# A change to a kernel

A Trainium2 kernel in Tile. Each change is traced through the code before it is run; then its result is given, and at the end why.

## The inputs

From the reference program:

~~~python
kernel_name = 'mk_flamingo_gated_d2_seqx_r8_9b3e4b'
~~~

The reference program's inputs, by name, type and shape:

~~~text
x: float32 [16, 128, 256]
ctx_2048: float32 [16, 128, 256]
mask_BxS2_if1: int32 [16, 128]
g_xattn: float32 [2]
g_ffn: float32 [2]
L0_xattn_ln_w: float32 [256]
L0_xattn_ln_b: float32 [256]
L0_xattn_wq: float32 [2048, 256]
L0_xattn_wq_scale: float32 []
L0_xattn_q_in_scale: float32 [256]
L0_xattn_wqx: float32 [2048, 256]
L0_xattn_wqx_scale: float32 []
L0_xattn_qx_in_scale: float32 [256]
L0_xattn_wk: float32 [1024, 256]
L0_xattn_wk_scale: float32 []
L0_xattn_k_in_scale: float32 [256]
L0_xattn_wv: float32 [1024, 256]
L0_xattn_wv_scale: float32 []
L0_xattn_v_in_scale: float32 [256]
L0_xattn_w_kv_x: float32 [2048, 256]
L0_xattn_qln_w: float32 [128]
L0_xattn_qln_b: float32 [128]
L0_xattn_kln_w: float32 [128]
L0_xattn_kln_b: float32 [128]
L0_xattn_qxln_w: float32 [128]
L0_xattn_qxln_b: float32 [128]
L0_xattn_kxln_w: float32 [128]
L0_xattn_kxln_b: float32 [128]
L0_xattn_wproj: float32 [256, 4096]
L0_xattn_proj_w_scale: float32 []
L0_xattn_proj_in_scale: float32 []
L0_xattn_proj_smooth: float32 [4096]
L0_ffn_gate_w: float32 [704, 256]
L0_ffn_up_w: float32 [704, 256]
L0_ffn_down_w: float32 [256, 704]
L0_ffn_gate_s: float32 [704]
L0_ffn_up_s: float32 [704]
L0_ffn_down_s: float32 [256]
L1_xattn_w_q: float32 [256, 256]
L1_xattn_w_k: float32 [64, 256]
L1_xattn_w_v: float32 [64, 256]
L1_xattn_w_o: float32 [256, 256]
L1_xattn_b_o: float32 [256]
L1_ffn_w_gate: float32 [256, 8]
L1_ffn_w1: float32 [8, 256, 1024]
L1_ffn_w2: float32 [8, 1024, 256]
~~~

## The kernel

This version passes the check below.

~~~python
import math
from contextlib import ExitStack
import concourse.bass as bass
import concourse.tile as tile
from concourse import mybir
from concourse.masks import make_identity
from concourse._compat import with_exitstack
F32 = mybir.dt.float32
F32R = mybir.dt.float32r
BF16 = mybir.dt.bfloat16
U16 = mybir.dt.uint16
I32 = mybir.dt.int32
AF = mybir.ActivationFunctionType
ALU = mybir.AluOpType
AX = mybir.AxisListType
P = 128
B = 16
DM = 256
KD = DM // P
EPS = 1e-5
FP8_MAX = 448.0
NEG = -1e30
C_LNW, C_LNB, C_IN, C_QLN, C_SM, C_GS, C_US, NVEC = 0, 2, 4, 12, 20, 52, 58, 64
S_WQ, S_WK, S_WV, S_WQX, S_WP, S_PIN, S_G, NSC = 0, 1, 2, 3, 4, 5, 6, 10
K_Q, K_K, K_V, K_QX = 0, 1, 2, 3
@with_exitstack
def flamingo_kernel(
    ctx: ExitStack,
    tc: tile.TileContext,
    x_in: bass.AP,
    ctxT: bass.AP,
    mask: bass.AP,
    vecs: bass.AP,
    scalars: bass.AP,
    wqT: bass.AP,
    wqxT: bass.AP,
    wkT: bass.AP,
    wvT: bass.AP,
    wkvxT: bass.AP,
    wprojT: bass.AP,
    gateT: bass.AP,
    upT: bass.AP,
    downT: bass.AP,
    down_s: bass.AP,
    aqT: bass.AP,
    akT: bass.AP,
    avT: bass.AP,
    aoT: bass.AP,
    b_o: bass.AP,
    w_gate: bass.AP,
    w1: bass.AP,
    w2: bass.AP,
    out: bass.AP,
):
    nc = tc.nc
    NI = upT.shape[1]
    NE = w_gate.shape[1]
    FF = w1.shape[2]
    CAP = B * P // NE
    NH, NG, HD = 32, 8, 8
    const = ctx.enter_context(tc.tile_pool(name="const", bufs=1))
    small = ctx.enter_context(tc.tile_pool(name="small", bufs=3))
    psum0 = ExitStack()
    psum = psum0.enter_context(tc.tile_pool(name="psum", bufs=2, space=bass.MemoryType.PSUM))
    dram = ctx.enter_context(tc.tile_pool(name="dram", bufs=1, space=bass.MemoryType.DRAM))
    def ps(tag, shape, bufs):
        return psum.tile(shape, F32, tag=tag, name=f"ps_{tag}", bufs=bufs)
    def ps_mm(shape):
        return ps("mm", shape, 2)
    def ps_tr(shape):
        return ps("tr", shape, 2)
    def ps_sc(shape):
        return ps("sc", shape, 2)
    def ps_pv(shape):
        return ps("pv", shape, 1)
    def ps_acc(shape):
        return ps("acc", shape, 1)
    def wait_for(ins, other, reason):
        tc.add_manual_dep(
            ins.ins, other.ins.name,
            mybir.DependencyInfo(mybir.DependencyClass.Sync, mybir.DependencyReason.DATA),
            reason=reason,
        )
    def kpn(ap):
        return ap.rearrange("(k p) n -> p k n", p=P)
    vec = const.tile([P, NVEC], F32, name="vec")
    sc = const.tile([P, NSC], F32, name="sc")
    nc.sync.dma_start(out=vec, in_=vecs)
    nc.sync.dma_start(out=sc, in_=scalars.partition_broadcast(P))
    ident = const.tile([P, P], F32, name="ident")
    make_identity(nc, ident)
    r_in = const.tile([P, 8], F32, name="r_in")
    nc.vector.reciprocal(r_in, vec[:, C_IN : C_IN + 8])
    r_sm = const.tile([P, 32], F32, name="r_sm")
    nc.vector.reciprocal(r_sm, vec[:, C_SM : C_SM + 32])
    tg = const.tile([P, 4], F32, name="tg")
    nc.scalar.activation(tg, sc[:, S_G : S_G + 4], AF.Tanh)
    projsc = const.tile([P, 1], F32, name="projsc")
    nc.vector.tensor_tensor(projsc, sc[:, S_WP : S_WP + 1], sc[:, S_PIN : S_PIN + 1], ALU.mult)
    nc.vector.tensor_tensor(projsc, projsc, tg[:, 0:1], ALU.mult)
    def layer_norm(pool, rows, y=None):
        n = len(rows)
        st = small.tile([P, n, 6], F32, tag="ln_st", name="ln_st")
        mv = small.tile([P, n, 2], F32, tag="ln_mv", name="ln_mv")
        if y is None:
            y = pool.tile([P, n, DM], F32, tag="ln_y", name="ln_y")
        for j, r in enumerate(rows):
            nc.vector.bn_stats(st[:, j, :], r)
            nc.vector.bn_aggr(mv[:, j, :], st[:, j, :])
        v = small.tile([P, n], F32, tag="ln_v", name="ln_v")
        nc.vector.tensor_scalar(v, mv[:, :, 1], EPS, None, ALU.add)
        rstd = rsqrt(small, v, n, "ln", 2)
        for j, r in enumerate(rows):
            nc.vector.tensor_scalar(
                y[:, j, :], r, mv[:, j, 0:1], rstd[:, j : j + 1], ALU.subtract, ALU.mult
            )
        return y
    def transposed(pool, y, n, tag):
        t = pool.tile([P, KD, n * P], F32, tag=tag, name=tag)
        for k in range(KD):
            pt = ps_tr([P, n, P])
            for j in range(n):
                nc.tensor.transpose(pt[:, j, :], y[:, j, k * P : (k + 1) * P], ident)
            nc.any.tensor_copy(t[:, k, :], pt.rearrange("p n t -> p (n t)"))
        return t
    SCALE0 = 1.0 / math.sqrt(P)
    NST = 512
    wsc = const.tile([P, 8], F32, name="wsc")
    for kind in range(4):
        nc.vector.tensor_scalar(
            wsc[:, 2 * kind : 2 * kind + 2], vec[:, C_IN + 2 * kind : C_IN + 2 * kind + 2],
            sc[:, kind : kind + 1], None, ALU.mult,
        )
    hv = const.tile([P, 8], F32, name="hv")
    nc.vector.tensor_copy(hv, vec[:, C_QLN : C_QLN + 8])
    for c in (0, 4):
        nc.vector.tensor_scalar(hv[:, c : c + 2], hv[:, c : c + 2], SCALE0, None, ALU.mult)
    def rsqrt(pool, v, n, tag, bufs):
        r = pool.tile([P, n], F32, tag=f"{tag}_r", name=f"{tag}_r", bufs=bufs)
        a = pool.tile([P, n], F32, tag=f"{tag}_a", name=f"{tag}_a", bufs=bufs)
        nc.scalar.activation(a, v, AF.Ln)
        nc.scalar.activation(r, a, AF.Exp, scale=-0.5)
        nc.vector.tensor_tensor(a, r, r, ALU.mult)
        nc.vector.tensor_tensor(a, a, v, ALU.mult)
        nc.vector.tensor_scalar(a, a, -0.5, 1.5, ALU.mult, ALU.add)
        nc.vector.tensor_tensor(r, r, a, ALU.mult)
        return r
    act_set = nc.scalar.preload_act_table_set("natural_log_exp_and_others")
    tc.keep_in_program_order(act_set)
    def split(st, scale, hi, lo):
        if scale is None:
            nc.scalar.copy(hi, st)
            nc.vector.tensor_tensor(lo, st, hi.bitcast(F32), ALU.subtract)
        else:
            nc.scalar.activation(hi, st, AF.Copy, scale=scale)
            nc.vector.scalar_tensor_tensor(
                lo, st, scale, hi.bitcast(F32), ALU.mult, ALU.subtract
            )
    def center(st, dst):
        nh = NST // P
        sh = st.rearrange("p (h d) -> p h d", d=P)
        mean = small.tile([P, nh], F32, tag="wmean", name="wmean")
        nc.vector.tensor_reduce(mean, sh, AX.X, ALU.add)
        nc.vector.tensor_scalar(mean, mean, 1.0 / P, None, ALU.mult)
        nc.gpsimd.tensor_tensor(
            dst.rearrange("p (h d) -> p h d", d=P), sh,
            mean[:, :, None].to_broadcast([P, nh, P]), ALU.subtract,
        )
    def e4m3(dsts, y, pool):
        n = y.shape[1]
        e = pool.tile([P, n], BF16, tag="e8_e", name="e8_e")
        t = pool.tile([P, n], BF16, tag="e8_t", name="e8_t")
        nc.vector.tensor_scalar(y, y, FP8_MAX, -FP8_MAX, ALU.min, ALU.max)
        nc.vector.tensor_scalar(
            e.bitcast(U16), y.bitcast(U16), 0x7F80, None, ALU.bitwise_and
        )
        nc.vector.tensor_scalar(e, e, 2.0**-6, 24.0, ALU.max, ALU.mult)
        nc.vector.tensor_tensor(t, y, e, ALU.add)
        def last():
            at = 0
            for dst in dsts:
                part = slice(at, at + dst.shape[1])
                nc.gpsimd.tensor_tensor(dst, t[:, part], e[:, part], ALU.subtract)
                at += dst.shape[1]
        return last
    xqx = dram.tile([B, P, KD * P], F32, name="xqx")
    x1 = dram.tile([B, P, DM], F32, name="x1")
    NU = 2 * B
    xp = ctx.enter_context(tc.tile_pool(name="xp", bufs=1, side="right"))
    x = []
    with (
        tc.tile_pool(name="w0", bufs=1, side="right") as wp,
        tc.tile_pool(name="a0", bufs=2, reuse_waits="tile") as ap,
    ):
        wt = {}
        wpr = {}
        def load_split(kind, src, c):
            for k in range(KD):
                st = ap.tile([P, NST], F32, tag="stage", name="stage", bufs=3)
                nc.sync.dma_start(
                    out=st, in_=src[k * P : (k + 1) * P, c * NST : (c + 1) * NST]
                )
                scale = wsc[:, 2 * kind + k : 2 * kind + k + 1]
                if kind != K_V:
                    center(st, st)
                slot = "q" if kind == K_QX else "qkv"[kind]
                hi, lo = (
                    (xp if i and slot != "q" else wp).tile(
                        [P, NST], F32R, tag=f"w{slot}{i}{k}{c}", name=f"w{slot}{i}{k}{c}"
                    )
                    for i in range(2)
                )
                split(st, scale, hi, lo)
                wt[kind, 0, k, c], wt[kind, 1, k, c] = hi, lo
        def load_kvx(c, kv):
            for k in range(KD):
                slot = "kv"[kv]
                t = wp.tile([P, NST], F32, tag=f"w{slot}0{k}{c}", name=f"wx{slot}{k}{c}")
                c0 = kv * 1024 + c * NST
                nc.sync.dma_start(out=t, in_=wkvxT[k * P : (k + 1) * P, c0 : c0 + NST])
                if kv == 0:
                    center(t, t)
                wt["kvx", kv, k, c] = t
        def load_proj(cross, q):
            n = NST // DM
            dst = wp.tile([P, 4, 2, DM], F32R, tag=f"wp{q}", name=f"wp{q}")
            for c in range(0, 4, n):
                h0 = 16 * cross + 4 * q + c
                st = ap.tile([P, n, DM], F32, tag="stage", name="stage", bufs=3)
                nc.sync.dma_start(out=st, in_=kpn(wprojT)[:, h0 : h0 + n, :])
                split(st, None, dst[:, c : c + n, 0, :], dst[:, c : c + n, 1, :])
            wpr[cross, q] = dst
        norms = {}
        def stats(g):
            xg = ap.tile([P, 4, DM], F32, tag="xg", name="xg", bufs=1)
            nc.sync.dma_start(
                out=xg, in_=x_in[4 * g : 4 * g + 4].rearrange("b s d -> s b d")
            )
            mv = small.tile([P, 4, 2], F32, tag="mv0", name="mv0", bufs=2)
            for j in range(4):
                stx = small.tile([P, 6], F32, tag="st0", name="st0")
                nc.vector.bn_stats(stx, xg[:, j, :])
                nc.vector.bn_aggr(mv[:, j, :], stx)
            v1 = small.tile([P, 4], F32, tag="v1", name="v1", bufs=1)
            nc.vector.tensor_scalar(v1, mv[:, :, 1], EPS, None, ALU.add)
            r1 = rsqrt(small, v1, 4, "x1", 1)
            v2 = small.tile([P, 4], F32, tag="v2", name="v2", bufs=1)
            nc.vector.tensor_tensor(v2, r1, r1, ALU.mult)
            nc.vector.tensor_tensor(v2, v2, mv[:, :, 1], ALU.mult)
            nc.vector.tensor_scalar(v2, v2, EPS, None, ALU.add)
            r2 = rsqrt(small, v2, 4, "x2", 1)
            rr = small.tile([P, 4], F32, tag="rr", name="rr", bufs=2)
            nc.vector.tensor_tensor(rr, r1, r2, ALU.mult)
            for j in range(4):
                norms[4 * g + j] = (xg[:, j, :], mv[:, j, 0:1], rr[:, j : j + 1])
        class Unit:
            def __init__(self, u):
                self.b = u % B
                self.cross = u // B
                self.raws = {}
                self.qT = {}
                self.sc = {}
                self.e = {}
                self.eT = {}
                self.pv = {}
                self.cat = {}
                self.pm = {}
            def load(self):
                b = self.b
                if self.cross:
                    cx = ap.tile([P, KD, P], F32, tag="ctx", name="ctx")
                    nc.sync.dma_start(out=cx, in_=kpn(ctxT)[:, :, b * P : (b + 1) * P])
                    xx = ap.tile([P, KD * P], F32R, tag="xx", name="xx")
                    nc.sync.dma_start(out=xx.bitcast(F32), in_=xqx[b])
                    self.kv_lhs = [cx[:, k, :] for k in range(KD)]
                    self.q_lhs = [xx[:, k * P : (k + 1) * P] for k in range(KD)]
            def prep_norm(self):
                if self.cross:
                    return
                xb, mean, rr = norms[self.b]
                xh = ap.tile([P, DM], F32, tag="xh", name="xh")
                nc.vector.tensor_scalar(xh, xb, mean, rr, ALU.subtract, ALU.mult)
                self.xh = xh
            def prep_tr(self):
                if self.cross:
                    return
                lnT = ap.tile([P, KD, P], F32, tag="lnT", name="lnT")
                pt = ps_tr([P, KD, P])
                for k in range(KD):
                    nc.tensor.transpose(pt[:, k, :], self.xh[:, k * P : (k + 1) * P], ident)
                for k in range(KD):
                    nc.vector.tensor_scalar(
                        lnT[:, k, :], pt[:, k, :], vec[:, C_LNW + k : C_LNW + k + 1],
                        vec[:, C_LNB + k : C_LNB + k + 1], ALU.mult, ALU.add,
                    )
                self.lnT = lnT
            def prep_scale(self):
                if self.cross:
                    return
                y = ap.tile([P, 8, P], BF16, tag="in_y", name="in_y", bufs=1)
                nc.gpsimd.tensor_tensor(
                    y.rearrange("p (i k) t -> p i k t", k=KD),
                    self.lnT[:, None, :, :].to_broadcast([P, 4, KD, P]),
                    r_in.rearrange("p (i k) -> p i k", k=KD)[:, :, :, None].to_broadcast(
                        [P, 4, KD, P]
                    ),
                    ALU.mult,
                )
                self.y = y
            def prep_round(self):
                if self.cross:
                    return
                xs = ap.tile([P, 6 * P], F32R, tag="xs", name="xs")
                xx = ap.tile([P, KD * P], F32R, tag="xx", name="xx")
                self.last = e4m3([xs, xx], self.y.rearrange("p i t -> p (i t)"), ap)
                self.xs, self.xx = xs, xx
            def prep_last(self):
                if self.cross:
                    return
                self.last()
                nc.sync.dma_start(out=xqx[self.b], in_=self.xx.bitcast(F32))
                lhs = [
                    [self.xs[:, (2 * kind + k) * P : (2 * kind + k + 1) * P] for k in range(KD)]
                    for kind in range(3)
                ]
                self.q_lhs, self.k_lhs, self.v_lhs = lhs[K_Q], lhs[K_K], lhs[K_V]
            def project(self, blk):
                if self.cross and not 2 <= blk <= 5:
                    kv, c = divmod(blk, 6)
                    ops = [(self.kv_lhs[k], wt["kvx", kv, k, c]) for k in range(KD)]
                else:
                    if 2 <= blk <= 5:
                        kind, c, lhs = (K_QX if self.cross else K_Q), blk - 2, self.q_lhs
                    elif blk < 2:
                        kind, c, lhs = K_K, blk, self.k_lhs
                    else:
                        kind, c, lhs = K_V, blk - 6, self.v_lhs
                    ops = [(lhs[k], wt[kind, i, k, c]) for i in range(2) for k in range(KD)]
                pm = ps_mm([P, 512])
                for i, (l, r) in enumerate(ops):
                    nc.tensor.matmul(pm, l, r, start=(i == 0), stop=(i == len(ops) - 1))
                self.pm[blk] = pm
            def evict(self, blk):
                pm = self.pm.pop(blk)
                if blk >= 6:
                    if blk == 6:
                        self.vt = ap.tile([P, 1024], F32, tag="vt", name="vt")
                    c = blk - 6
                    nc.scalar.copy(self.vt[:, c * 512 : (c + 1) * 512], pm)
                    return
                raw = ap.tile([P, 4, P], F32, tag="raw", name="raw", bufs=9)
                nc.scalar.copy(raw.rearrange("p h d -> p (h d)"), pm)
                self.raws[blk] = raw
            def bn(self, blk):
                if blk >= 6:
                    return
                if blk == 0:
                    self.st = small.tile([P, 24, 6], F32, tag="q_st", name="q_st", bufs=2)
                for j in range(4):
                    nc.vector.bn_stats(self.st[:, 4 * blk + j, :], self.raws[blk][:, j, :])
            def rstd(self):
                st = self.st
                var = small.tile([P, 24], F32, tag="q_var", name="q_var", bufs=1)
                dif = small.tile([P, 24], F32, tag="q_dif", name="q_dif", bufs=1)
                nc.vector.tensor_tensor(dif, st[:, :, 1], st[:, :, 4], ALU.subtract)
                nc.vector.scalar_tensor_tensor(dif, dif, 0.25, dif, ALU.mult, ALU.mult)
                nc.vector.scalar_tensor_tensor(
                    var, st[:, :, 2], P * EPS, st[:, :, 5], ALU.add, ALU.add
                )
                nc.vector.scalar_tensor_tensor(var, var, 1.0 / P, dif, ALU.mult, ALU.add)
                self.r = rsqrt(small, var, 24, "q", 2)
            def mult_q(self, c):
                self.mult(c + 2)
            def heads_q(self, c):
                self.heads(c + 2)
            def mult(self, blk):
                src = self.raws[blk]
                nc.gpsimd.tensor_tensor(
                    src, src, self.r[:, 4 * blk : 4 * blk + 4, None].to_broadcast([P, 4, P]),
                    ALU.mult,
                )
            def heads(self, blk):
                src = self.raws.pop(blk)
                pt = ps_tr([P, 4, P])
                for j in range(4):
                    nc.tensor.transpose(pt[:, j, :], src[:, j, :], ident)
                if blk < 2:
                    if blk == 0:
                        self.kT = ap.tile([P, 8, P], F32, tag="kT", name="kT")
                    dst = self.kT[:, 4 * blk : 4 * blk + 4, :]
                else:
                    dst = ap.tile([P, 4, P], F32, tag="qT", name="qT")
                    self.qT[blk - 2] = dst
                col = (4 if self.cross else 0) + (2 if blk < 2 else 0)
                nc.scalar.activation(
                    dst, pt, AF.Identity, scale=hv[:, col : col + 1], bias=hv[:, col + 1 : col + 2]
                )
            def scores(self, c):
                qT = self.qT.pop(c)
                pscore = ps_sc([P, 4, P])
                for j in range(4):
                    nc.tensor.matmul(
                        pscore[:, j, :], qT[:, j, :], self.kT[:, 2 * c + j // 2, :],
                        start=True, stop=True,
                    )
                self.sc[c] = pscore
            def top(self, c):
                mx = small.tile([P, 4], F32, tag="mx", name="mx")
                nc.vector.tensor_reduce(mx, self.sc[c], AX.X, ALU.max, negate=True)
                self.mx = mx
            def exp(self, c):
                pscore = self.sc.pop(c)
                sums = small.tile([P, 4], F32, tag="sums", name="sums")
                e = ap.tile([P, 4, P], F32, tag="e", name="e", bufs=3)
                for j in range(4):
                    nc.scalar.activation(
                        e[:, j, :], pscore[:, j, :], AF.Exp, bias=self.mx[:, j : j + 1],
                        accum_out=sums[:, j : j + 1],
                    )
                self.e[c] = (e, sums)
            def recip(self, c):
                sums = self.e[c][1]
                nc.vector.reciprocal(sums, sums)
            def divide(self, c):
                e, sums = self.e[c]
                nc.gpsimd.tensor_tensor(
                    e, e, sums[:, :, None].to_broadcast([P, 4, P]), ALU.mult
                )
            def probs(self, c):
                e, _ = self.e.pop(c)
                pt = ps_tr([P, 4, P])
                for j in range(4):
                    nc.tensor.transpose(pt[:, j, :], e[:, j, :], ident)
                eT = ap.tile([P, 4, P], F32, tag="eT", name="eT")
                nc.scalar.copy(eT, pt)
                self.eT[c] = eT
            def values(self, c):
                eT = self.eT.pop(c)
                pv = ps_pv([P, 4, P])
                for g in range(2):
                    gg = 2 * c + g
                    nc.tensor.matmul(
                        pv[:, 2 * g : 2 * g + 2, :], self.vt[:, gg * P : (gg + 1) * P],
                        eT[:, 2 * g : 2 * g + 2, :], start=True, stop=True,
                    )
                self.pv[c] = pv
            def smooth(self, c):
                pv = self.pv.pop(c)
                if c % 2 == 0:
                    self.cy = ap.tile([P, 8, P], BF16, tag="cat_y", name="cat_y")
                h0 = 16 * self.cross + 4 * c
                nc.vector.tensor_tensor(
                    self.cy[:, 4 * (c % 2) : 4 * (c % 2) + 4, :], pv,
                    r_sm[:, h0 : h0 + 4, None].to_broadcast([P, 4, P]), ALU.mult,
                )
            def quant(self, c):
                if c % 2 == 0:
                    return
                cat = ap.tile([P, 8, P], F32R, tag="cat", name="cat")
                self.clast = e4m3(
                    [cat.rearrange("p h s -> p (h s)")],
                    self.cy.rearrange("p h s -> p (h s)"), ap,
                )
                self.cat[c // 2] = cat
            def quant_last(self, c):
                if c % 2 == 1:
                    self.clast()
            def output(self, c):
                if c == 0:
                    self.acc = ps_acc([P, 2 * DM])
                    self.xb = ap.tile([P, DM], F32, tag="xb", name="xb")
                    src = x1[self.b] if self.cross else x_in[self.b]
                    nc.sync.dma_start(out=self.xb, in_=src)
                for j in range(4):
                    h = 4 * c + j
                    nc.tensor.matmul(
                        self.acc, self.cat[c // 2][:, h % 8, :], wpr[self.cross, c][:, j, :, :],
                        start=(h == 0), stop=(h == 15),
                    )
            def residual(self):
                xb = to = self.xb
                if self.cross:
                    if self.b % 2 == 0:
                        slot = f"w{'kv'[self.b // 8]}1{self.b // 4 % 2}{self.b // 2 % 2}"
                        pair = xp.tile([P, 2, DM], F32, tag=slot, name="x")
                        x.extend([pair[:, 0, :], pair[:, 1, :]])
                    to = x[self.b]
                for i in range(2):
                    nc.vector.scalar_tensor_tensor(
                        to, self.acc[:, i * DM : (i + 1) * DM], projsc, xb if i == 0 else to,
                        ALU.mult, ALU.add,
                    )
                if not self.cross:
                    nc.sync.dma_start(out=x1[self.b], in_=xb)
        units = [Unit(u) for u in range(NU)]
        loads = {}
        def at(n, f, *args):
            loads.setdefault(n, []).append((f, args))
        for c in range(2):
            at(-8, load_split, K_K, wkT, c)
            at(-6, load_split, K_Q, wqT, c)
            at(-5, load_split, K_Q, wqT, c + 2)
            at(-4, load_split, K_V, wvT, c)
            at(4 * B - 8 + c, load_kvx, c, 0)
            at(4 * B - 7 + c, load_split, K_QX, wqxT, c)
            at(4 * B - 6 + c, load_split, K_QX, wqxT, c + 2)
            at(4 * B - 4 + c, load_kvx, c, 1)
        for q in range(4):
            at(-2 + q // 2, load_proj, 0, q)
            at(4 * B + 2 + q, load_proj, 1, q)
        def do(n, lag, name, *args):
            m = n - lag
            if 0 <= m < 4 * NU:
                getattr(units[m // 4], name)(m % 4, *args)
        def once(n, step, name, *args):
            m = n - step
            if m % 4 == 0 and 0 <= m // 4 < NU:
                getattr(units[m // 4], name)(*args)
        def front(n, i):
            m = n + 5
            u, step = m // 4, m % 4
            return (units[u], 2 * step + i) if 0 <= u < NU else None
        first, last = -11, 4 * NU + 7
        for n in range(first, last + 1):
            for m in range(0, B, 4):
                if n == 4 * m - 11:
                    stats(m // 4)
            once(n, -8, "load")
            for f, args in loads.get(n, ()):
                f(*args)
            ab = [front(n, i) for i in range(2)]
            do(n, 1, "recip")
            do(n, 4, "quant_last")
            do(n, 1, "divide")
            do(n, 0, "scores")
            do(n, 2, "probs")
            do(n, 0, "top")
            do(n, 0, "exp")
            if ab[0]:
                ab[0][0].project(ab[0][1])
                ab[0][0].evict(ab[0][1])
            once(n, -6, "prep_last")
            do(n, 3, "values")
            do(n, 3, "smooth")
            if ab[0]:
                ab[0][0].bn(ab[0][1])
            once(n, -2, "rstd")
            for blk in range(2):
                once(n, -2, "mult", blk)
                once(n, -1, "heads", blk)
            do(n, -2, "mult_q")
            do(n, -1, "heads_q")
            do(n, 3, "quant")
            if ab[1]:
                ab[1][0].project(ab[1][1])
                ab[1][0].evict(ab[1][1])
                ab[1][0].bn(ab[1][1])
            do(n, 5, "output")
            once(n, 8, "residual")
            once(n, -8, "prep_norm")
            once(n, -8, "prep_tr")
            once(n, -7, "prep_scale")
            once(n, -7, "prep_round")
    G = 4
    NT = G * P
    NIC = (NI + P - 1) // P
    tp = ExitStack()
    wp = tp.enter_context(tc.tile_pool(name="w1", bufs=1, reuse_waits="tile"))
    fp = tp.enter_context(tc.tile_pool(name="f0", bufs=2, reuse_waits="tile"))
    NF = NI // P
    TAIL = NI - NF * P
    assert 2 * TAIL == P and NIC == NF + 1
    wgu = wp.tile([P, KD, 2 * NI], F32, name="wgu")
    us_tail = wp.tile([P, 1], F32, name="us_tail")
    wd = wp.tile([P, NIC, DM], F32, name="wd")
    dsb = wp.tile([P, DM], F32, name="dsb")
    nc.sync.dma_start(out=wgu[:, :, :NI], in_=kpn(gateT))
    nc.sync.dma_start(out=wgu[:, :, NI : NI + TAIL], in_=kpn(upT)[:, :, NF * P :])
    nc.sync.dma_start(out=wgu[:, :, NI + TAIL :], in_=kpn(upT)[:, :, : NF * P])
    nc.scalar.dma_start(out=wd[:, :NF, :], in_=kpn(downT[: NF * P, :]))
    nc.scalar.dma_start(out=wd[TAIL:, NF, :], in_=downT[NF * P :, :])
    nc.scalar.dma_start(out=us_tail[TAIL:, :], in_=vecs[:TAIL, C_US + NF : C_US + NIC])
    nc.scalar.dma_start(out=dsb, in_=down_s.partition_broadcast(P))
    nc.vector.tensor_scalar(dsb, dsb, tg[:, 2:3], None, ALU.mult)
    def gate_up(g):
        y = layer_norm(fp, [x[b] for b in range(g * G, (g + 1) * G)])
        hT = transposed(fp, y, G, "hT")
        hd = fp.tile([P, NIC, NT], F32, tag="hd", name="hd")
        for i in range(NIC):
            pg = ps_mm([P, NT])
            pu = ps_sc([P, NT]) if i < NF else pg
            for dst, c0 in ((pg, i * P), (pu, NI + TAIL + i * P))[: 2 if i < NF else 1]:
                for k in range(KD):
                    nc.tensor.matmul(
                        dst, wgu[:, k, c0 : c0 + P], hT[:, k, :],
                        start=(k == 0), stop=(k == KD - 1),
                    )
            gate = slice(0, P if i < NF else TAIL)
            up = slice(0 if i < NF else TAIL, P)
            us = vec[:, C_US + i : C_US + i + 1] if i < NF else us_tail
            sg = fp.tile([P, NT], F32, tag="sg", name="sg")
            nc.scalar.activation(
                sg[up, :], pg[gate, :], AF.Silu, scale=vec[gate, C_GS + i : C_GS + i + 1]
            )
            nc.vector.scalar_tensor_tensor(
                hd[up, i, :], pu[up, :], us[up, :], sg[up, :], ALU.mult, ALU.mult
            )
        return hd
    def down(b, hd, po):
        j = b % G
        for i in range(NIC):
            up = slice(0 if i < NF else TAIL, P)
            nc.tensor.matmul(
                po, hd[up, i, j * P : (j + 1) * P], wd[up, i, :],
                start=(i == 0), stop=(i == NIC - 1),
            )
        t = fp.tile([P, DM], F32, tag="fo", name="fo")
        nc.vector.tensor_tensor(t, po, dsb, ALU.mult)
        nc.vector.tensor_tensor(x[b], x[b], t, ALU.add)
    cp = ctx.enter_context(
        tc.tile_pool(name="w2", bufs=1, side="right", reuse_waits="tile")
    )
    rp = ctx.enter_context(
        tc.tile_pool(name="r1", bufs=2, side="right", reuse_waits="tile")
    )
    SCALE1 = 1.0 / math.sqrt(HD)
    NQ = NH // NG
    RW = 2 * DM + 2
    NONE = 2 * B * P
    disp = dram.tile([2 * B * P, RW], F32, name="disp")
    out_rows = out.rearrange("b s d -> (b s) d")
    empty = cp.tile([P, RW], F32, name="empty")
    nc.gpsimd.memset(empty, 0.0)
    nc.gpsimd.memset(empty[:, RW - 1 : RW].bitcast(I32), NONE)
    for j in range(B):
        nc.sync.dma_start(out=disp[j * P : (j + 1) * P, :], in_=empty)
    number = cp.tile([P, B], I32, name="number")
    nc.gpsimd.iota(number, pattern=[[P, B]], base=0, channel_multiplier=1)
    wgt = cp.tile([P, KD, NE], F32, name="wgt")
    nc.sync.dma_start(out=wgt, in_=kpn(w_gate))
    ones = cp.tile([P, P], F32, name="ones")
    nc.gpsimd.memset(ones, 1.0)
    before = cp.tile([P, P], F32, name="before")
    nc.gpsimd.affine_select(
        out=before, in_=ones, pattern=[[1, P]], compare_op=ALU.is_gt, fill=0.0,
        base=0, channel_multiplier=-1,
    )
    rank = cp.tile([P, NE], F32, name="rank")
    nc.gpsimd.iota(
        rank, pattern=[[-1, NE]], base=NE, channel_multiplier=0,
        allow_small_or_imprecise_dtypes=True,
    )
    spare = cp.tile([P, B], F32, name="spare")
    nc.gpsimd.iota(
        spare, pattern=[[P, B]], base=B * P, channel_multiplier=1,
        allow_small_or_imprecise_dtypes=True,
    )
    cum = cp.tile([P, NE], F32, name="cum")
    nc.vector.memset(cum, 0.0)
    slot_s = cp.tile([P, B], I32, name="slot_s")
    ROUTES = ((0, 4), (4, 4), (8, 4), (12, 3), (15, 1))
    toks = {}
    scatters, plain = [], []
    def route(b0, G):
        bs = range(b0, b0 + G)
        gsl = slice(b0, b0 + G)
        row = toks.pop(b0)
        y = row[:, :, 0:DM]
        layer_norm(rp, [row[:, j, DM : 2 * DM] for j in range(G)], y)
        yield
        hT = transposed(rp, y, G, "rT")
        yield
        lg = ps("mm", [P, G, NE], 1)
        for j in range(G):
            for k in range(KD):
                nc.tensor.matmul(
                    lg[:, j, :], hT[:, k, j * P : (j + 1) * P], wgt[:, k, :],
                    start=(k == 0), stop=(k == KD - 1),
                )
        yield
        lt = small.tile([P, G, NE], F32, tag="lt", name="lt")
        mx = small.tile([P, G], F32, tag="gmx", name="gmx")
        oh = small.tile([P, G, NE], F32, tag="oh", name="oh")
        ex = small.tile([P, G, NE], F32, tag="ex", name="ex")
        s1 = small.tile([P, G], F32, tag="s1", name="s1")
        shape = [P, G, NE]
        nc.vector.tensor_reduce(mx, lg, AX.X, ALU.max)
        nc.vector.tensor_tensor(lt, lg, mx[:, :, None].to_broadcast(shape), ALU.subtract)
        nc.scalar.activation(ex, lt, AF.Exp)
        nc.vector.tensor_reduce(s1, ex, AX.X, ALU.add)
        nc.vector.reciprocal(s1, s1)
        nc.vector.tensor_scalar(oh, lt, 0.0, None, ALU.is_equal)
        nc.vector.tensor_tensor(oh, oh, rank[:, None, :].to_broadcast(shape), ALU.mult)
        nc.vector.tensor_reduce(mx, oh, AX.X, ALU.max)
        nc.vector.tensor_tensor(oh, oh, mx[:, :, None].to_broadcast(shape), ALU.is_equal)
        prev = small.tile([P, G, NE], F32, tag="prev", name="prev")
        for j in range(G):
            nc.vector.tensor_copy(prev[:, j, :], cum)
            nc.vector.tensor_tensor(cum, cum, oh[:, j, :], ALU.add)
        yield
        pl = ps("mm", [P, G, NE], 1)
        nc.tensor.matmul(pl, before, oh, start=True, stop=False)
        nc.tensor.matmul(pl, ones, prev, start=False, stop=True)
        yield
        loc = small.tile([P, G], F32, tag="loc", name="loc")
        keep = small.tile([P, G], F32, tag="keep", name="keep")
        slot = small.tile([P, G], F32, tag="slot", name="slot")
        nc.vector.tensor_tensor(ex, pl, oh, ALU.mult)
        nc.vector.tensor_reduce(loc, ex, AX.X, ALU.add)
        nc.vector.tensor_scalar(keep, loc, float(CAP), None, ALU.is_lt)
        nc.vector.tensor_scalar(slot, mx, -float(CAP), float(NE * CAP), ALU.mult, ALU.add)
        nc.vector.tensor_tensor(slot, slot, loc, ALU.add)
        nc.vector.tensor_scalar(row[:, :, 2 * DM], s1, tg[:, 3:4], None, ALU.mult)
        nc.vector.tensor_copy(row[:, :, 2 * DM + 1].bitcast(I32), number[:, gsl])
        nc.vector.tensor_tensor(slot, slot, spare[:, gsl], ALU.subtract)
        nc.vector.tensor_tensor(slot, slot, keep, ALU.mult)
        nc.vector.tensor_tensor(slot_s[:, gsl], slot, spare[:, gsl], ALU.add)
        for j, b in enumerate(bs):
            ins = nc.gpsimd.indirect_dma_start(
                out=disp[:],
                out_offset=bass.IndirectOffsetOnAxis(ap=slot_s[:, b : b + 1], axis=0),
                in_=row[:, j, :],
                in_offset=None,
            )
            for other in scatters:
                tc.declare_no_dep(ins.ins, other.ins, reason="rows of different tokens")
            scatters.append(ins)
            plain.append(nc.sync.dma_start(out=out[b], in_=row[:, j, DM : 2 * DM]))
    f1 = ExitStack()
    cq = f1.enter_context(tc.tile_pool(name="a1c", bufs=1, side="right", reuse_waits="tile"))
    gp = f1.enter_context(tc.tile_pool(name="a1f", bufs=2, side="right", reuse_waits="tile"))
    aq = cq.tile([P, KD, DM], F32, name="aq")
    ak = cq.tile([P, KD, DM], F32, name="ak")
    av = cq.tile([P, KD, NG * HD], F32, name="av")
    ao = cq.tile([P, KD, DM], F32, name="ao")
    bo = cq.tile([P, DM], F32, name="bo")
    nc.sync.dma_start(out=aq, in_=kpn(aqT))
    nc.sync.dma_start(out=ak, in_=kpn(akT))
    nc.sync.dma_start(out=av, in_=kpn(avT))
    nc.sync.dma_start(out=ao, in_=kpn(aoT))
    nc.sync.dma_start(out=bo, in_=b_o.partition_broadcast(P))
    identb = cq.tile([P, P], BF16, name="identb")
    nc.vector.tensor_copy(identb, ident)
    causal = cq.tile([P, P], F32, name="causal")
    nc.gpsimd.memset(causal, 0.0)
    nc.gpsimd.affine_select(
        out=causal, in_=causal, pattern=[[-1, P]], compare_op=ALU.is_ge, fill=NEG,
        base=0, channel_multiplier=1,
    )
    hmask = cq.tile([P, NQ], F32, name="hmask")
    nc.vector.memset(hmask, 0.0)
    for q in range(P // 32):
        rows = hmask[32 * q : 32 * q + 32, :]
        nc.gpsimd.memset(rows, 1.0)
        nc.gpsimd.affine_select(
            out=rows, in_=rows, pattern=[[-HD, NQ]], compare_op=ALU.is_ge, fill=0.0,
            base=0, channel_multiplier=1,
        )
        nc.gpsimd.affine_select(
            out=rows, in_=rows, pattern=[[HD, NQ]], compare_op=ALU.is_ge, fill=0.0,
            base=HD - 1, channel_multiplier=-1,
        )
    ones8 = cq.tile([P, NQ, 32], F32, name="ones8")
    vpads = [cq.tile([P, NG, NQ, 32], F32, name=f"vpad{i}") for i in range(2)]
    nc.gpsimd.memset(ones8, 0.0)
    for i in range(NQ):
        nc.gpsimd.memset(ones8[:, i, HD * i : HD * i + HD], 1.0)
    for t in vpads:
        nc.gpsimd.memset(t, 0.0)
    front = {}
    def load(g):
        cT = gp.tile([P, KD, NT], F32, tag="cT", name="cT")
        nc.gpsimd.dma_start(out=cT, in_=kpn(ctxT)[:, :, g * NT : (g + 1) * NT])
        mi = gp.tile([P, NT], I32, tag="mi", name="mi", bufs=1)
        nc.sync.dma_start(
            out=mi, in_=mask[g * NT : (g + 1) * NT].partition_broadcast(P)
        )
        comb = gp.tile([P, G, P], BF16, tag="comb", name="comb")
        pad = gp.tile([P, NT], F32, tag="pad", name="pad", bufs=1)
        nc.vector.tensor_scalar(pad, mi, 0.0, NEG, ALU.is_equal, ALU.mult)
        nc.vector.tensor_tensor(
            comb, pad.rearrange("p (b t) -> p b t", b=G),
            causal[:, None, :].to_broadcast([P, G, P]), ALU.min,
        )
        front[g] = {"cT": cT, "comb": comb}
    def norm(g):
        rows = [x[b] for b in range(g * G, (g + 1) * G)]
        st = small.tile([P, G, 6], F32, tag="ln_st", name="ln_st")
        mv = small.tile([P, G, 2], F32, tag="ln_mv", name="ln_mv")
        v = small.tile([P, G], F32, tag="ln_v", name="ln_v")
        y = gp.tile([P, G, DM], F32, tag="ln_y", name="ln_y", bufs=1)
        for j, r in enumerate(rows):
            nc.vector.bn_stats(st[:, j, :], r)
            nc.vector.bn_aggr(mv[:, j, :], st[:, j, :])
        nc.vector.tensor_scalar(v, mv[:, :, 1], EPS, None, ALU.add)
        rstd = rsqrt(small, v, G, "l1", 2)
        for j, r in enumerate(rows):
            nc.gpsimd.tensor_scalar(
                y[:, j, :], r, mv[:, j, 0:1], rstd[:, j : j + 1], ALU.subtract, ALU.mult
            )
        front[g]["y"] = y
    def turn(g):
        y = front[g]["y"]
        hT = gp.tile([P, KD, NT], F32, tag="hT", name="hT", bufs=1)
        for k in range(KD):
            pt = psum.tile([P, G, P], F32, tag="tr", name="ps_tr", bufs=2)
            for j in range(G):
                nc.tensor.transpose(pt[:, j, :], y[:, j, k * P : (k + 1) * P], ident)
            nc.scalar.copy(hT[:, k, :], pt.rearrange("p n t -> p (n t)"))
        front[g]["hT"] = hT
    def qk(g, i, c):
        f = front[g]
        if c == 0:
            f[i] = gp.tile([P, KD, NT], F32, tag="qk"[i], name="qk"[i] + "T")
        w, src = ((aq, f["hT"]), (ak, f["cT"]))[i]
        pm = psum.tile([P, NT], F32, tag="mm", name="ps_mm")
        for k in range(KD):
            nc.tensor.matmul(
                pm, w[:, k, c * P : (c + 1) * P], src[:, k, :],
                start=(k == 0), stop=(k == KD - 1),
            )
        if i == 0:
            nc.scalar.activation(f[i][:, c, :], pm, AF.Copy, scale=SCALE1)
        else:
            nc.scalar.copy(f[i][:, c, :], pm)
    kbs, vps, es, eTs, oTs, scs, mxs = {}, {}, {}, {}, {}, {}, {}
    def keys(b):
        g, j = divmod(b, G)
        f = front[g]
        tok = slice(j * P, (j + 1) * P)
        kb = ap.tile([P, KD, NQ, P], F32, tag="kb", name="kb")
        for c in range(KD):
            nc.gpsimd.tensor_tensor(
                kb[:, c], f[1][:, c, None, tok].to_broadcast([P, NQ, P]),
                hmask[:, :, None].to_broadcast([P, NQ, P]), ALU.mult,
            )
        pm = psum.tile([P, NG, HD], F32, tag="mm", name="ps_mm")
        for k in range(KD):
            nc.tensor.matmul(
                pm, f["cT"][:, k, tok], av[:, k, :], start=(k == 0), stop=(k == KD - 1)
            )
        vp = vpads[b % 2]
        for i in range(NQ):
            nc.vector.tensor_copy(vp[:, :, i, HD * i : HD * i + HD], pm)
        kbs[b], vps[b] = kb, vp
    def scores(n):
        b, c, p = n // 4, n // 2 % 2, n % 2
        g, j = divmod(b, G)
        f = front[g]
        tok = slice(j * P, (j + 1) * P)
        s = psum.tile([P, 2, NQ, P], F32, tag="sc", name="ps_sc", bufs=2)
        for i in range(2):
            nc.tensor.matmul(
                s[:, i], identb, f["comb"][:, j, None, :].to_broadcast([P, NQ, P]),
                start=True, stop=False,
            )
        with tc.high_priority(offset=100):
            for i in range(2):
                rows = slice(32 * (2 * p + i), 32 * (2 * p + i) + 32)
                nc.tensor.matmul(
                    s[:, i], f[0][rows, c, tok], kbs[b][rows, c], start=False, stop=True
                )
        scs[n] = s
    def top(n):
        mx = small.tile([P, 8], F32, tag="mx8", name="mx8")
        nc.vector.tensor_reduce(
            mx, scs[n].rearrange("p i h t -> p (i h) t"), AX.X, ALU.max, negate=True
        )
        mxs[n] = mx
    def exp(n):
        s, mx = scs.pop(n), mxs.pop(n)
        e = ap.tile([P, 8, P], F32, tag="e", name="e", bufs=3)
        for i in range(8):
            nc.scalar.activation(
                e[:, i, :], s[:, i // NQ, i % NQ, :], AF.Exp, bias=mx[:, i : i + 1]
            )
        es[n] = e
    def probs(n):
        e = es.pop(n)
        eT = ap.tile([P, 2, NQ, P], F32, tag="eT", name="eT", bufs=3)
        for i in range(2):
            pt = psum.tile([P, NQ, P], F32, tag="tr", name="ps_tr", bufs=2)
            for h in range(NQ):
                nc.tensor.transpose(pt[:, h, :], e[:, NQ * i + h, :], ident)
            nc.vector.tensor_copy(eT[:, i], pt)
        eTs[n] = eT
    def values(n):
        if n % 2 == 0:
            return
        b, c = n // 4, n // 2 % 2
        if c == 0:
            oTs[b] = ap.tile([P, KD, P], F32, tag="oT", name="oT")
        o = psum.tile([P, 2, P], F32, tag="pv", name="ps_pv", bufs=1)
        for t in range(2):
            for h in range(NQ):
                for q in range(4):
                    lhs = ones8[:, h, :] if t else vps[b][:, 4 * c + q, h, :]
                    nc.tensor.matmul(
                        o[32 * q : 32 * q + 32, t, :], lhs,
                        eTs[n - 1 + q // 2][:, q % 2, h, :],
                        start=(h == 0), stop=(h == NQ - 1),
                    )
        r = ap.tile([P, P], F32, tag="rsum", name="rsum")
        nc.vector.reciprocal(r, o[:, 1, :])
        nc.vector.tensor_tensor(oTs[b][:, c, :], o[:, 0, :], r, ALU.mult)
    def output(b):
        oT = oTs.pop(b)
        pw = psum.tile([P, DM], F32, tag="mm", name="ps_mm")
        for k in range(KD):
            nc.tensor.matmul(pw, oT[:, k, :], ao[:, k, :], start=(k == 0), stop=(k == KD - 1))
        t = ap.tile([P, DM], F32, tag="t", name="t")
        nc.vector.tensor_tensor(t, pw, bo, ALU.add)
        b0, count = next(r for r in ROUTES if r[0] <= b < r[0] + r[1])
        if b == b0:
            toks[b] = rp.tile([P, count, RW], F32, tag="row", name="row")
        nc.vector.scalar_tensor_tensor(
            toks[b0][:, b - b0, DM : 2 * DM], t, tg[:, 1:2], x[b], ALU.mult, ALU.add
        )
    def front_step(g, i):
        if i == 0:
            load(g)
            norm(g)
        elif i == 3:
            turn(g)
        elif 5 <= i < 9:
            qk(g, (i - 5) // 2, (i - 5) % 2)
    hds = {}
    for g in range(B // G):
        hd = gate_up(g)
        if g == B // G - 1:
            break
        for b in range(g * G, (g + 1) * G):
            down(b, hd, ps_pv([P, DM]) if b % 2 else ps_acc([P, DM]))
            if g == 1:
                for i in range(3 * (b % G), 3 * (b % G) + 3):
                    front_step(0, i)
    psum0.close()
    act_set = nc.scalar.preload_act_table_set("natural_log_exp_and_others")
    tc.keep_in_program_order(act_set)
    f2 = ExitStack()
    ap = f2.enter_context(tc.tile_pool(name="a1", bufs=2, side="right", reuse_waits="tile"))
    psum = f2.enter_context(
        tc.tile_pool(
            name="psum1", bufs=1, space=bass.MemoryType.PSUM, reuse_waits="tile"
        )
    )
    N1 = 4 * B
    routes = []
    for n in range(-2, N1 + 5):
        if 0 <= n < N1:
            scores(n)
            top(n)
        if 0 <= n - 1 < N1:
            probs(n - 1)
        if 0 <= n < N1:
            exp(n)
        if 0 <= n < G:
            down(B - G + n, hd, psum.tile([P, DM], F32, tag="mm", name="ps_mm"))
            if n == G - 1:
                tp.close()
                ep = ctx.enter_context(tc.tile_pool(name="e1", bufs=2, reuse_waits="tile"))
        if 0 <= n - 2 < N1:
            values(n - 2)
        m = n + 2
        if m % 4 == 0 and 0 <= m < N1:
            keys(m // 4)
        g, i = divmod(n + 12, 16)
        if 1 <= g < B // G:
            front_step(g, i)
        for stages in routes:
            next(stages, None)
        m = n - 4
        if m % 4 == 3 and 0 <= m < N1:
            output(m // 4)
            for b0, count in ROUTES:
                if m // 4 == b0 + count - 1:
                    routes.append(route(b0, count))
    for stages in routes:
        for _ in stages:
            pass
    f2.close()
    f1.close()
    psum = ctx.enter_context(
        tc.tile_pool(
            name="psum2", bufs=2, space=bass.MemoryType.PSUM, reuse_waits="tile"
        )
    )
    NFC = FF // P
    NCC = CAP // P
    for e in range(NE):
        w1t = ep.tile([P, KD, FF], F32, tag="w1t", name="w1t")
        w2t = ep.tile([P, NFC, DM], F32, tag="w2t", name="w2t")
        nc.scalar.dma_start(out=w1t, in_=kpn(w1[e]))
        nc.scalar.dma_start(out=w2t, in_=kpn(w2[e]))
        xe = ep.tile([P, NCC, RW], F32, tag="xe", name="xe")
        ins = nc.sync.dma_start(
            out=xe, in_=disp[e * CAP : (e + 1) * CAP, :].rearrange("(c p) d -> p c d", p=P)
        )
        for other in scatters:
            wait_for(ins, other, "every token may be here")
        xT = transposed(ep, xe[:, :, 0:DM], NCC, "xT")
        hT = ep.tile([P, NFC, CAP], F32, tag="heT", name="heT")
        for f in range(NFC):
            ph = ps_mm([P, CAP])
            for k in range(KD):
                nc.tensor.matmul(
                    ph, w1t[:, k, f * P : (f + 1) * P], xT[:, k, :],
                    start=(k == 0), stop=(k == KD - 1),
                )
            nc.scalar.activation(hT[:, f, :], ph, AF.Gelu_apprx_tanh)
        oe = ep.tile([P, NCC, DM], F32, tag="oe", name="oe")
        for c in range(NCC):
            po = ps_sc([P, DM])
            for f in range(NFC):
                nc.tensor.matmul(
                    po, hT[:, f, c * P : (c + 1) * P], w2t[:, f, :],
                    start=(f == 0), stop=(f == NFC - 1),
                )
            nc.vector.scalar_tensor_tensor(
                oe[:, c, :], po, xe[:, c, 2 * DM : 2 * DM + 1], xe[:, c, DM : 2 * DM],
                ALU.mult, ALU.add,
            )
            ins = nc.gpsimd.indirect_dma_start(
                out=out_rows,
                out_offset=bass.IndirectOffsetOnAxis(
                    ap=xe[:, c, 2 * DM + 1 : 2 * DM + 2].bitcast(I32), axis=0
                ),
                in_=oe[:, c, :],
                in_offset=None,
                bounds_check=B * P - 1,
                oob_is_err=False,
            )
            for other in plain:
                wait_for(ins, other, "the plain row comes first")
def _laid_out(i):
    import numpy as np
    def t(a):
        return np.ascontiguousarray(np.asarray(a).T)
    def cols(name, n=None):
        a = np.asarray(i[name]).reshape(-1)
        n = -(-a.size // P) if n is None else n
        return np.concatenate([a, np.zeros(n * P - a.size, a.dtype)]).reshape(n, P)
    a0, f0, a1, f1 = "L0_xattn_", "L0_ffn_", "L1_xattn_", "L1_ffn_"
    vec_names = [
        "ln_w", "ln_b", "q_in_scale", "k_in_scale", "v_in_scale", "qx_in_scale",
        "qln_w", "qln_b", "kln_w", "kln_b", "qxln_w", "qxln_b", "kxln_w", "kxln_b", "proj_smooth",
    ]
    vecs = [cols(a0 + n) for n in vec_names] + [cols(f0 + "gate_s"), cols(f0 + "up_s")]
    sc_names = [a0 + n for n in (
        "wq_scale", "wk_scale", "wv_scale", "wqx_scale", "proj_w_scale", "proj_in_scale"
    )] + ["g_xattn", "g_ffn"]
    ctx = np.asarray(i["ctx_2048"])
    wk1 = np.asarray(i[a1 + "w_k"])
    return [
        ("x", np.ascontiguousarray(i["x"])),
        ("ctxT", t(ctx.reshape(-1, ctx.shape[-1]))),
        ("mask", np.ascontiguousarray(i["mask_BxS2_if1"]).reshape(-1)),
        ("vecs", t(np.concatenate(vecs))),
        ("scalars", np.concatenate([np.asarray(i[n]).reshape(-1) for n in sc_names])),
        ("wqT", t(i[a0 + "wq"])),
        ("wqxT", t(i[a0 + "wqx"])),
        ("wkT", t(i[a0 + "wk"])),
        ("wvT", t(i[a0 + "wv"])),
        ("wkvxT", t(i[a0 + "w_kv_x"])),
        ("wprojT", t(i[a0 + "wproj"])),
        ("gateT", t(i[f0 + "gate_w"])),
        ("upT", t(i[f0 + "up_w"])),
        ("downT", t(i[f0 + "down_w"])),
        ("down_s", np.ascontiguousarray(i[f0 + "down_s"])),
        ("aqT", t(i[a1 + "w_q"])),
        ("akT", t(np.repeat(wk1.reshape(8, 1, 8, -1), 4, axis=1).reshape(256, -1))),
        ("avT", t(i[a1 + "w_v"])),
        ("aoT", t(i[a1 + "w_o"])),
        ("b_o", np.ascontiguousarray(i[a1 + "b_o"])),
        ("w_gate", np.ascontiguousarray(i[f1 + "w_gate"])),
        ("w1", np.ascontiguousarray(i[f1 + "w1"])),
        ("w2", np.ascontiguousarray(i[f1 + "w2"])),
    ]
def kernel(**inputs):
    import concourse.bacc as _bacc
    from concourse.bass_utils import run_bass_kernel_spmd as _run
    nc = _bacc.Bacc("TRN2", target_bir_lowering=False, num_devices=1)
    arrays, args = {}, []
    for name, a in _laid_out(inputs):
        arrays[f"in_{name}"] = a
        args.append(
            nc.dram_tensor(
                f"in_{name}", a.shape, mybir.dt.from_np(a.dtype), kind="ExternalInput"
            ).ap()
        )
    args.append(nc.dram_tensor("out_x", (B, P, DM), F32, kind="ExternalOutput").ap())
    with tile.TileContext(nc) as tc:
        flamingo_kernel(tc, *args)
    r = _run(nc, [arrays], core_ids=[0])
    return r.results[0]["out_x"]
~~~

## The check

Each version is built for the chip and then run in the instruction-level simulator with its race detector on. The run must end, and the outputs must be finite and agree with the reference within bounds. A version can fail by a data race, a semaphore race, a deadlock, NaN or inf, wrong values, a read of memory that it has not written, or a refusal by the build. The simulator fills memory that was never written with NaN and refuses most reads of bytes that still belong to an earlier tile. Tile gives a tile its slot at its first write; tiles of one tag take their slots in the order in which the code first writes them, while other ready work may be reordered; a deadlock over slots is found when the kernel is built. The race detector takes semaphore waits and drains, with what follows from them, as order. Queue order serves between TensorE's matmuls and transposes, except in the row-tile case below; on another engine it does not order a compute instruction's write after an earlier compute instruction's read, whatever the distance. It also counts as data races, when nothing orders them, two engines on one PSUM bank and 32-partition quadrant, reads included; two matmuls from different row tiles of one tiling mode into one bank and quadrant; and two Pool instructions in which different Q7 cores both read or both write the same 16 partitions, the cores being counted from each operand's start partition. A wait on an engine's compute instruction covers its earlier compute instructions. Most reads of SBUF or PSUM bytes last written under another tensor's name are refused, padding included.

## Change 1, to the kernel above

~~~diff
--- before.py
+++ after.py
@@ -348,7 +348,7 @@
                     c = blk - 6
                     nc.scalar.copy(self.vt[:, c * 512 : (c + 1) * 512], pm)
                     return
-                raw = ap.tile([P, 4, P], F32, tag="raw", name="raw", bufs=9)
+                raw = ap.tile([P, 4, P], F32, tag="raw", name="raw", bufs=10)
                 nc.scalar.copy(raw.rearrange("p h d -> p (h d)"), pm)
                 self.raws[blk] = raw
             def bn(self, blk):
@@ -520,17 +520,18 @@
             m = n + 5
             u, step = m // 4, m % 4
             return (units[u], 2 * step + i) if 0 <= u < NU else None
-        first, last = -11, 4 * NU + 7
+        first, last = -12, 4 * NU + 8
         for n in range(first, last + 1):
             for m in range(0, B, 4):
-                if n == 4 * m - 11:
+                if n == 4 * m - 12:
                     stats(m // 4)
             once(n, -8, "load")
             for f, args in loads.get(n, ()):
                 f(*args)
             ab = [front(n, i) for i in range(2)]
+            once(n, -2, "rstd")
             do(n, 1, "recip")
-            do(n, 4, "quant_last")
+            do(n, 5, "quant_last")
             do(n, 1, "divide")
             do(n, 0, "scores")
             do(n, 2, "probs")
@@ -539,28 +540,27 @@
             if ab[0]:
                 ab[0][0].project(ab[0][1])
                 ab[0][0].evict(ab[0][1])
-            once(n, -6, "prep_last")
+            once(n, -7, "prep_last")
             do(n, 3, "values")
             do(n, 3, "smooth")
             if ab[0]:
                 ab[0][0].bn(ab[0][1])
-            once(n, -2, "rstd")
             for blk in range(2):
-                once(n, -2, "mult", blk)
-                once(n, -1, "heads", blk)
+                once(n, blk - 2, "mult", blk)
+                once(n, blk - 1, "heads", blk)
             do(n, -2, "mult_q")
             do(n, -1, "heads_q")
-            do(n, 3, "quant")
+            do(n, 4, "quant")
             if ab[1]:
                 ab[1][0].project(ab[1][1])
                 ab[1][0].evict(ab[1][1])
                 ab[1][0].bn(ab[1][1])
-            do(n, 5, "output")
-            once(n, 8, "residual")
-            once(n, -8, "prep_norm")
-            once(n, -8, "prep_tr")
-            once(n, -7, "prep_scale")
-            once(n, -7, "prep_round")
+            do(n, 6, "output")
+            once(n, 9, "residual")
+            once(n, -8, "prep_round")
+            once(n, -9, "prep_scale")
+            once(n, -10, "prep_norm")
+            once(n, -10, "prep_tr")
     G = 4
     NT = G * P
     NIC = (NI + P - 1) // P
~~~

### Trace

1. The hunks, in order.
 - `raw` goes from `bufs=9` to `bufs=10`: one more 2048-byte slot per partition in pool a0.
 - `first, last` becomes -12 and 4*NU+8; `stats` moves to n = 4m-12 (`xg`, `mv0`, `rr`).
 - `rstd` moves up the body, still at step -2 (`q_st`, `q_r`).
 - `quant_last` lag goes 4 to 5 (`e8_e`, `e8_t`, `cat`).
 - `prep_last` goes -6 to -7 (`xs`, `xx`, DRAM `xqx`).
 - `mult`/`heads` of block 1 move one step later (`raw`, `kT`).
 - `quant` lag goes 3 to 4 (`cat_y`, `e8_*`).
 - `output` 5 to 6, `residual` 8 to 9 (`acc`, `cat`, `xb`).
 - `prep_round` -8, `prep_scale` -9, `prep_norm`/`prep_tr` -10, in reversed order (`in_y`, `lnT`, `xh`).

2. Space. a0 in bytes: stage 6144, xg 4096, ctx, xx and xh 6144, lnT 2048, in_y 2048, xs 6144, e8_e and e8_t 8192, vt 8192, raw 20480, kT 8192, qT 4096, e 6144, eT 4096, cat_y 4096, cat 8192, xb 2048. The lnT entry is 2 x 1024. The sum is 100352. w0 holds 4 k tiles, 4 v tiles and 16 q tiles of 2048 plus four `wp` tiles of 8192: 81920. xp holds 8 x 2048 = 16384. That makes 198656; const adds about 1.1 KB and small about 5 KB. The Trainium skill's SBUF page gives about 208 KiB (212992) usable, so about 8 KB remains. The space question closes.

3. Raw slots. Unit u evicts blocks 0,1 at n=4u-5, 2,3 at 4u-4, 4,5 at 4u-3. Heads pop block 0 at 4u-1, block 1 at 4u, blocks 2..5 at 4u-1..4u+2. With ten slots, raw number 6(u+1)+5, written at 4u+1, needs 6u+2 earlier raw tiles released, the last of them (blocks 0 and 2 of unit u) read at 4u-1. Number 6(u+2)+0 at 4u+3 needs 6u+3 released, the last of them (block 1 or 3 of unit u) read at 4u. Every needed release lies in an earlier trip, so no cycle arises.

4. `rstd` at the top of n=4u-2. Its inputs are `q_st` rows 0..23, from `bn` of blocks 0..5, the last at 4u-3. `bn` returns for blk >= 6. All rows are written. `mult(0)` follows in the same trip. This closes.

5. Block 1 later. `scores(0)` at n=4u sits before `heads(1)` in the body. It reads `self.kT[:, 2 * c + j // 2, :]`, rows 0 and 1, written by `heads(0)` at 4u-1. `scores(1)` reads 2,3. `scores(2)` at 4u+2 is the first to need rows 4,5, written at 4u. This closes.

6. Prep chain. Unit 0: stats n=-12, norm and transpose -10, scale -9, round -8, last -7, first projection -5. Apart from the norm, which still stands before the transpose in the same trip, each producer is in an earlier trip, so the reversed order in the body is harmless. `xg` has one buffer: group g's last `prep_norm` is at 16g+2, the next stats at 16g+4. For n=-12, `stats(0)` is reached because `first` is -12. `xs` of unit u+2 is written at 4u+1, after unit u's last projection at 4u-2. Unit 16's load of `xqx[0]` at n=56 is traced after unit 0's store at -7. This closes.

7. `e8_e`/`e8_t`, two slots. Round is at n = 0 mod 4 and its last at 1; `quant(1)` at 1 comes after `prep_last` in the body, with its last at 2; `quant(3)` at 3, with its last at 0 before the next round. At most one pair is open. This closes.

8. `cat_y`. Does `quant` still see the tile that its two `smooth` calls filled? The creating lines are
 `if c % 2 == 0:` / `self.cy = ap.tile([P, 8, P], BF16, tag="cat_y", name="cat_y")`,
 and the write covers `self.cy[:, 4 * (c % 2) : 4 * (c % 2) + 4, :]`. The reader takes `self.cy.rearrange("p h s -> p (h s)")`, all eight rows, from the attribute at call time.
 Unit 0 by hand:
 - n=3: `smooth(0)` creates tile A and writes rows 0..3. `quant(3-4)` is out of range.
 - n=4: `smooth(1)` writes A rows 4..7. `quant(0)` returns, c being even.
 - n=5: `do(n, 3, "smooth")` comes first in the body, m=2: c is even, so `self.cy` becomes a new tile B and rows 0..3 are written. Then `do(n, 4, "quant")`, m=1, c odd: e4m3 receives B.
 - n=6: `smooth(3)` writes B rows 4..7, after that read.
 - n=7: `quant(3)` reads B again.
 In the old schedule both lags were 3, so `quant(1)` ran at n=4 on A. Here A is never read.

9. What B holds at n=5. The first instruction of e4m3 is
 `nc.vector.tensor_scalar(y, y, FP8_MAX, -FP8_MAX, ALU.min, ALU.max)`
 over 1024 bf16 columns. Columns 0..511 are `smooth(2)`. Columns 512..1023 of B have no write traced before the read; `smooth(3)` is traced later and Tile keeps it after the read. If B takes the second `cat_y` slot, those bytes have never been written and hold the NaN fill. If it takes A's slot, they still carry A's name. Both are reads of bytes that B never wrote. No later write can be moved ahead to mend it, since the dependency follows the traced order.

10. Middle and last trips. Unit 16 at n=69 does the same: `smooth(2)` rebinds, then `quant(1)` reads. Unit 31 at n=129 likewise. From the third `cat_y` tile on, a slot is always reused, so those reads meet bytes of an earlier tile under any slot choice. Were all reads allowed, `cat[0]` would hold heads 8..11 in place of heads 0..3 and leftovers in rows 4..7, so the values would be wrong as well.

11. The tail of the pipeline. `cat[0]` comes from last at 4u+6, and `output(0)` is at 4u+6 later in the body. `output(3)` is at 4u+9 and residual at 4u+9 after it. Unit 31 ends at n=133, inside last=136. `acc` of unit u is read at 4u+9, before `output(0)` of u+1 at 4u+10. This closes.

12. Weighing. Slots, space and the prep chain hold. The `cy` rebind is met on every schedule at unit 0, n=5. The forecast is a refused read of unwritten or foreign bytes at the clip in e4m3. A NaN report is the nearer alternative, should B's first slot be fresh and the fill be noticed only as a value; wrong numbers rank below.

Verdict before the run: it reads memory that it has not written, or goes out of bounds (chance of passing: 2 in 100).

### Result

The version read memory that it had not written, or went out of bounds.

~~~text
RuntimeError: Attempt to read data for sbuf tensor cat_y_894 (id: 202) accessed memory that's partially uninitialized
~~~

## Trying a fix

Steps 8 and 9: `cat_y_894` (id 202) is the rebound `self.cy`, half written when `quant` clips it. One tile per head pair cures it. The lag slip also reaches `load_proj(1, q)`: n=66+q now precedes unit 15's `output(q)`, so it moves one trip.

~~~diff
--- before.py
+++ after.py
@@ -265,4 +265,5 @@
                 self.pv = {}
                 self.cat = {}
+                self.cy = {}
                 self.pm = {}
             def load(self):
@@ -448,8 +449,8 @@
                 pv = self.pv.pop(c)
                 if c % 2 == 0:
-                    self.cy = ap.tile([P, 8, P], BF16, tag="cat_y", name="cat_y")
+                    self.cy[c // 2] = ap.tile([P, 8, P], BF16, tag="cat_y", name="cat_y")
                 h0 = 16 * self.cross + 4 * c
                 nc.vector.tensor_tensor(
-                    self.cy[:, 4 * (c % 2) : 4 * (c % 2) + 4, :], pv,
+                    self.cy[c // 2][:, 4 * (c % 2) : 4 * (c % 2) + 4, :], pv,
                     r_sm[:, h0 : h0 + 4, None].to_broadcast([P, 4, P]), ALU.mult,
                 )
@@ -460,5 +461,5 @@
                 self.clast = e4m3(
                     [cat.rearrange("p h s -> p (h s)")],
-                    self.cy.rearrange("p h s -> p (h s)"), ap,
+                    self.cy.pop(c // 2).rearrange("p h s -> p (h s)"), ap,
                 )
                 self.cat[c // 2] = cat
@@ -508,5 +509,5 @@
         for q in range(4):
             at(-2 + q // 2, load_proj, 0, q)
-            at(4 * B + 2 + q, load_proj, 1, q)
+            at(4 * B + 3 + q, load_proj, 1, q)
         def do(n, lag, name, *args):
             m = n - lag
~~~

`quant(1)` now reads the tile that `smooth(0)` and `smooth(1)` filled. Two `cat_y` slots suffice: the tile begun at 4u+3 is read at 4u+5 and its slot is wanted again at 4u+7. The projection weights load at 67+q, after unit 15's reads and before unit 16's at 70+q. No space is added. A slot cycle or hidden race elsewhere in the shifted schedule remains the main risk, and a small one. Chance of passing: 88 in 100.

The patched version passed the check.

The patched version passed, which confirms the key per tile; it was not run on a chip. A `cat_y` tile holds eight heads, from two values of `c`, and not a head pair; each such tile existed before the patch, and the patch only keeps each under its own key `c // 2`. The key cures the fault and keeps every lag of the change. The `load_proj` hunk was not tested alone. Its order was no proven fault: Tile makes the first write to the reused `wp` slot wait for unit 15's reads. Moving it restores the spacing of the kernel above: one trip after unit 15's `output(q)` and three trips before unit 16's. Putting `smooth` after `quant` in the body would be another place to mend (not run).

## Why change 1 failed

The deciding rule is the code's Python binding at call time: `quant` takes whatever tile the attribute holds when it is called, while the refusal is the checker's. Before the change, equal lags let `quant(1)` run at n=4, ahead of the rebind.

A chip would give wrong values too (not run): by the code, `cat[0]` would hold heads 8..11 in rows 0..3 and leftovers in rows 4..7.

The trace in hindsight. The forecast was right, and by the real cause. Step 8 decided it with its trip table, and step 9 followed the rebound tile to the columns unwritten at the clip. Both hold.

The result settles step 9's alternatives as to kind: a refused read of uninitialized bytes, so step 12's NaN alternative did not occur. The wrong values of step 10 stay not run.

The trace did not follow the `wp` tiles, whose load at 66+q comes to stand before unit 15's `output(q)` in the same trip. No run showed a fault there. The patched version's pass agrees with the closings on space, `raw` slots and the prep chain as far as the simulator goes.

To carry over. When a software-pipeline change moves the calls of one stage, by its lag or by its place in the body, check each attribute that it shares with a stage that does not move with it: the holder must not be rebound before its reader is called, or it needs a key per tile.
